# A change to a kernel

A Trainium2 kernel in raw Bass. Each change is traced through the code before it is run; then its result is given, and at the end why.

## The inputs

The reference program's inputs, by name, type and shape:

~~~text
x: float32 [32, 64, 256]
ctx_2048: float32 [32, 64, 256]
mask_BxS2_bf1: bool [32, 64]
L0_xattn_ln1_w: float32 [256]
L0_xattn_ln1_b: float32 [256]
L0_xattn_q_w: float32 [256, 256]
L0_xattn_q_b: float32 [256]
L0_xattn_k_w: float32 [256, 256]
L0_xattn_k_b: float32 [256]
L0_xattn_v_w: float32 [256, 256]
L0_xattn_v_b: float32 [256]
L0_xattn_cproj_w: float32 [256, 256]
L0_xattn_cproj_b: float32 [256]
L0_xattn_ln2_w: float32 [256]
L0_xattn_ln2_b: float32 [256]
L0_xattn_fc_w: float32 [256, 1024]
L0_xattn_fc_b: float32 [1024]
L0_xattn_proj_w: float32 [1024, 256]
L0_xattn_proj_b: float32 [256]
~~~

## The kernel

This version passes the check below. Parts that the changes do not touch are left out, as marked.

~~~python
from contextlib import ExitStack
import numpy as np
import concourse.bass as bass
from concourse import mybir
F32 = mybir.dt.float32
F32R = mybir.dt.float32r
BF16 = mybir.dt.bfloat16
U8 = mybir.dt.uint8
ALU = mybir.AluOpType
ACT = mybir.ActivationFunctionType
AX = mybir.AxisListType
P = 128
B, S, D, H = 32, 64, 256, 16
HD = D // H
INNER = 4 * D
N = B * S
KC = D // P
MB = INNER // P
GT = 256
TT = GT // P
G = N // GT
# ... lines 22 to 25 left out
MASKED = -(2.0 ** 100)
PARTS = 3
Q_SLOTS = (0, 0, 0, 1, 1, 2)
K_SLOTS = (0, 1, 2, 0, 1, 0)
MASK_ROW = HD * len(Q_SLOTS)
# ... lines 31 to 37 stand in the diff
def head_pos(h):
    return (h % 8) * 2 + h // 8
class Group:
    def __init__(self, j, c):
        self.j, self.c = j, c
        self.slot = c % 2
    def count(self, per_group, k=0):
        const = per_group * self.c + k
        if isinstance(self.j, int):
            return 2 * per_group * self.j + const
        return self.j * (2 * per_group) + const
    def loads(self, per_load, before=0):
        const = per_load * (self.c // 2 + 1 - before)
        if isinstance(self.j, int):
            return per_load * self.j + const
        return self.j * per_load + const
    def start(self):
        return self.count(GT)
def wait(eng, sem, value):
    if isinstance(value, int) and value <= 0:
        return
    eng.wait_ge(sem, value)
def build(nc, x, ctx_t, mask, cols, cproj_b, proj_b, q_w, k_w, v_w, cproj_w, fc_w, proj_w, out):
# ... lines 61 to 63 left out
    out_rows = out.rearrange("(t p) d -> p t d", p=P)
    with ExitStack() as stack:
# ... lines 66 to 72 left out
        w_raw = {n: sb(f"w_raw_{n}", [P, KC, D]) for n in names}
        w_hi = {n: sb(f"w_hi_{n}", [P, KC, D], F32R) for n in names}
        w_lo = {n: sb(f"w_lo_{n}", [P, KC, D], F32R) for n in names}
        fc_raw = sb("fc_raw", [P, KC, INNER])
        fc_hi = sb("fc_hi", [P, KC, INNER], F32R)
        fc_lo = sb("fc_lo", [P, KC, INNER], F32R)
        proj_raw = sb("proj_raw", [P, MB, D])
        proj_hi = sb("proj_hi", [P, MB, D], F32R)
        proj_lo = sb("proj_lo", [P, MB, D], F32R)
        col = sb("col", [P, N_COLS])
        q_bias = sb("q_bias", [P, KC])
        fc_bias = sb("fc_bias", [P, MB])
# ... lines 85 to 124 left out
        hb = [sb(f"hb{s}", [P, TT, D]) for s in range(2)]
# ... lines 126 to 140 left out
        bank5 = psum("bank5", [P, 2, 256])
# ... lines 142 to 144 left out
        w_loaded = {n: sem(f"w_loaded_{n}") for n in ("q", "k", "v", "c", "fc", "proj")}
# ... lines 146 to 150 left out
        q_stacked = [sem(f"q_stacked{s}") for s in range(2)]
        k_stacked = [sem(f"k_stacked{s}") for s in range(2)]
        stored = [sem(f"stored{s}") for s in range(2)]
# ... lines 154 to 158 left out
        stacks_set = [sem(f"stacks_set{s}") for s in range(2)]
# ... lines 160 to 162 left out
        w_high = sem("w_high")
        w_split = sem("w_split")
        bias_summed = sem("bias_summed")
        bias_ready = sem("bias_ready")
# ... lines 167 to 172 left out
        shifted = sem("shifted")
# ... lines 174 to 177 left out
        mlp_made = sem("mlp_made")
        k_lead = sem("k_lead")
        k_second = sem("k_second")
        q_lead = sem("q_lead")
        q_second = sem("q_second")
# ... lines 183 to 203 left out
        k_left = sem("k_left")
        q_left = sem("q_left")
# ... lines 206 to 212 left out
        y_made = sem("y_made")
        ctx_high = sem("ctx_high")
        ctx_split = sem("ctx_split")
        rs1_made = sem("rs1_made")
        rs2_made = sem("rs2_made")
        xb_made = sem("xb_made")
        hb_made = sem("hb_made")
        k_third = sem("k_third")
        q_third = sem("q_third")
        o_split = sem("o_split")
        block = stack.enter_context(nc.Block())
        def set_stack(eng, s, stacks, word):
            eng.memset(stacks[s][MASK_ROW:P, :, :].rearrange("p h t -> p (h t)").bitcast(F32), word) \
               .then_inc(stacks_set[s], 1)
        def first_full(c):
            return c.c == 0 and isinstance(c.j, int)
        def late(g):
            return isinstance(g.j, int) and g.count(1) >= G - 2
        def fc_bank(g, m):
            return (bank5, bank6)[m % 2] if late(g) else (bank4, bank5)[m % 2]
        def mlp_out(g, t):
# ... lines 234 to 253 stand in the diff
                for k in range(PARTS):
                    sp.wait_ge(made[k], g.count(1, 1))
                    for n in range(len(slots)):
                        if slots[n] == k:
                            sp.dma_start(stacks[g.slot][HD * n:HD * (n + 1), :, :]
                                         .rearrange("r (h m) t -> r h (m t)", m=KC),
                                         part[name, k][:].rearrange("p m t -> p (m t)")) \
                              .then_inc(stacked[g.slot], 16)
            def stack_mask(g):
                sp.dma_start(k_stack[g.slot][MASK_ROW:MASK_ROW + 1, :, :],
                             mask_row[0:1, bass.ds(g.start(), GT)].unsqueeze(1).broadcast_to([1, H, GT])) \
                  .then_inc(k_stacked[g.slot], 16)
            def stack_k(g):
                stack_up(g, "k", K_SLOTS, k_stack, k_stacked, (k_lead, k_second, k_third))
            def stack_q(g):
                stack_up(g, "q", Q_SLOTS, q_stack, q_stacked, (q_lead, q_second, q_third))
            def first_step(a):
                stack_k(a)
                sp.wait_ge(stacks_set[0], 1)
# ... lines 273 to 296 stand in the diff
                sp.dma_start(x_in[g.slot][:], x_rows[:, bass.ds(g.count(TT), TT), :]).then_inc(x_loaded[g.slot], 16)
            def load_ctx(g):
                wait(sp, ctx_split, g.count(1, -1))
                sp.dma_start(ctx_in[g.slot][:],
                             ctx_v[:, :, bass.ds(g.start(), GT)]).then_inc(ctx_loaded[g.slot], 16)
            def load_w(name, dst, w):
                sp.dma_start(dst[:], w.rearrange("(k p) n -> p k n", p=P)).then_inc(w_loaded[name], 16)
            load_ctx(Group(0, 0))
            load_w("k", w_raw["k"], k_w)
            load_x(Group(0, 0))
            load_w("v", w_raw["v"], v_w)
            sp.dma_start(col[:], cols[:, :]).then_inc(col_loaded, 16)
            load_w("q", w_raw["q"], q_w)
            sp.dma_start(mask_u8[:], mask.rearrange("(a n) -> a n", a=1)).then_inc(mask_loaded, 16)
            load_w("c", w_raw["c"], cproj_w)
            sp.dma_start(cb_rows[:], cproj_b.rearrange("(a n) -> a n", a=1).broadcast_to([P, D])).then_inc(rows_loaded, 16)
            load_w("fc", fc_raw, fc_w)
            sp.dma_start(pb_rows[:], proj_b.rearrange("(a n) -> a n", a=1).broadcast_to([P, D])).then_inc(rows_loaded, 16)
            load_ctx(Group(0, 1))
# ... lines 316 to 332 stand in the diff
        def _(pool):
            gp = nc.gpsimd
            gp.memset(ident[:], 0.0).then_inc(idents_zeroed, 1)
            gp.memset(ident_b[:], 0.0).then_inc(idents_zeroed, 1)
            gp.memset(power[:], -0.5)
# ... lines 338 to 348 left out
            def rest_of_ctx(a):
                pool.wait_ge(ctx_loaded[a.slot], a.loads(16))
                wait(pool, v_made, a.count(1))
                pool.wait_ge(ctx_high, a.count(1, 1))
                gp.tensor_tensor(ctx_lo[:], ctx_in[a.slot][:], ctx_hi[:].bitcast(F32),
                                 ALU.subtract).then_inc(ctx_split, 1)
            def scale_1(a):
                pool.wait_ge(var1_made, a.count(1, 1))
                wait(pool, z_made, a.count(1))
                gp.tensor_tensor(rs1[:], ve1[:], power[:], ALU.pow).then_inc(rs1_made, 1)
            def x_and_bias(a):
                pool.wait_ge(x_loaded[a.slot], a.loads(16))
                wait(pool, hid_made, a.count(2, -2))
# ... lines 362 to 410 stand in the diff
                if not (isinstance(g.j, int) and g.c == 0):
                    wait(pool, stacked[before.slot], before.loads(per_load))
                gp.tensor_tensor(part[n, 2][:], rest[n][:], part[n, 1][:], ALU.subtract).then_inc(made, 1)
            def row_scale(g, p):
                pool.wait_ge(var2_made, g.count(2, p + 1))
                gp.tensor_tensor(rs2[:, p:p + 1], ve2[:, p:p + 1], power[:, 0:1], ALU.pow).then_inc(rs2_made, 1)
            def keep_hidden(g, p):
                pool.wait_ge(hid_made, g.count(2, p + 1))
                if p == 0:
                    wait(pool, y_made, g.count(1, -1))
                gp.tensor_tensor(hb[g.slot][:, p, :], hid[:, p, :], pb_rows[:], ALU.add).then_inc(hb_made, 1)
            def rest_of_o(g, p):
# ... lines 423 to 429 stand in the diff
            def fetch_table(func):
                sc.activation(table_scratch[:], power[0:1, 0:1], func)
            def lead(g, n, made, bank, bias, stacked, per_load, first):
                act.wait_ge(made, g.count(1, 1))
                before = Group(g.j, g.c - 1)
                if not (isinstance(g.j, int) and g.c == 0):
                    wait(act, stacked[before.slot], before.loads(per_load))
                for m in range(KC):
                    last = sc.activation(part[n, 0][:, m, :], bank[:, m, :], ACT.Identity, bias=bias[:, m:m + 1])
                last.then_inc(first, 1)
            def second(g, n, left, made):
                act.wait_ge(left, g.count(1, 1))
                sc.copy(part[n, 1][:], rest[n][:]).then_inc(made, 1)
            def keep_maxima(g, p):
                act.wait_ge(n_turned, g.count(2, p + 1))
                wait(act, shifted, g.count(4, 2 * p))
                sc.copy(n_t[:], n_t_ps).then_inc(n_kept, 1)
            def exp(g, p):
                wait(act, weighed, g.count(2, p - 1))
                for s in range(2):
                    act.wait_ge(shifted, g.count(4, 2 * p + s + 1))
                    sc.activation(probs[p][:, 4 * s:4 * s + 4, :, :],
                                  scores[:, s, :].rearrange("p (h b q) -> p h b q", h=4, b=2),
                                  ACT.Exp, scale=SCALE).then_inc(exped, 1)
            def o_lead(g, p):
                act.wait_ge(o_made, g.count(2, p + 1))
                wait(act, projected, g.count(2, p))
                sc.copy(o_hi[:], o[:]).then_inc(o_high, 1)
            def chunk(g, m):
                act.wait_ge(fc_made, g.count(4, m + 1))
                for h in range(2):
                    last = sc.activation(gelu[:, 2 * m + h, :], fc_bank(g, m)[:, h, :], ACT.Gelu_apprx_tanh,
                                         bias=fc_bias[:, 2 * m + h:2 * m + h + 1])
                last.then_inc(gelued, 1)
            def high(dst, src, count):
                sc.copy(dst[:], src[:]).then_inc(count, 1)
            def high_of_ctx(a):
                act.wait_ge(ctx_loaded[a.slot], a.loads(16))
                wait(act, v_made, a.count(1))
                high(ctx_hi, ctx_in[a.slot], ctx_high)
            def high_of_z2(c):
                act.wait_ge(z2_turned, c.count(1, 1))
                wait(act, fc_made, c.count(4))
                high(z2_hi, bank0, z2_high)
            def keep_even_v(a, zeroed=False):
# ... lines 475 to 477 left out
                wait(act, weighed, a.count(2, -2))
                for par in range(2):
                    last = sc.copy(
                        v_bd[a.slot][S * par:S * par + S, :, :, par, :]
# ... lines 482 to 484 left out
            def high_of_z(a):
                act.wait_ge(z_turned, a.count(1, 1))
                wait(act, q_made, a.count(1))
                high(z_hi, bank1, z_high)
            def lead_k(a):
# ... lines 490 to 495 stand in the diff
                high_of_ctx(a)
                act.wait_ge(w_loaded["q"], 16)
                act.wait_ge(col_loaded, 16)
                for k in range(KC):
                    w1 = col[:, COLS["ln1_w"] + k:COLS["ln1_w"] + k + 1]
                    last = sc.activation(w_hi["q"][:, k, :], w_raw["q"][:, k, :], ACT.Copy, scale=w1)
                last.then_inc(w_high, 1)
                act.wait_ge(w_loaded["v"], 16)
# ... lines 504 to 575 stand in the diff
            def rest_of_w(name, count):
                dve.wait_ge(w_high, count)
                ve.tensor_tensor(w_lo[name][:], w_raw[name][:], w_hi[name][:].bitcast(F32),
                                 ALU.subtract).then_inc(w_split, 1)
            def carry_wait():
                ve.memset(wait_carrier[:], 0.0)
            def maxima(g, p):
                dve.wait_ge(scored, g.count(2, p + 1))
                ve.reduce_max(mx[:], scores[:, :, :].rearrange("p s (h k) -> p (s h) k", k=S),
                              AX.X).then_inc(maxed, 1)
                dve.wait_ge(maxed, g.count(2, p + 1))
                wait(dve, n_turned, g.count(2, p))
                ve.tensor_scalar(n_parts[:, 0, :], mx[:], -1.0, None, ALU.mult).then_inc(n_lead, 1)
                dve.wait_ge(n_lead, g.count(2, p + 1))
                ve.scalar_tensor_tensor(n_rest[:], mx[:], -1.0, n_parts[:, 0, :],
                                        ALU.mult, ALU.subtract).then_inc(n_left, 1)
                dve.wait_ge(n_left, g.count(2, p + 1))
                ve.tensor_copy(n_parts[:, 1, :], n_rest[:]).then_inc(n_second, 1)
                dve.wait_ge(n_second, g.count(2, p + 1))
                ve.tensor_tensor(n_parts[:, 2, :], n_rest[:], n_parts[:, 1, :], ALU.subtract).then_inc(n_split, 1)
            def hidden(g, p):
# ... lines 597 to 599 left out
                wait(dve, hb_made, g.count(2, p - 1))
                ve.tensor_tensor(hid[:, p, :], bank[:, 0, :], xb[g.slot][:, p, :], ALU.add).then_inc(hid_made, 1)
                dve.wait_ge(hid_made, g.count(2, p + 1))
                ve.bn_stats(st2[:, p, :], hid[:, p, :]).then_inc(st2_made, 1)
            def variance2(g, p):
                dve.wait_ge(st2_made, g.count(2, p + 1))
                carry_wait()
                ve.bn_aggr(mv2[:, p, :], st2[:, p, :]).then_inc(mv2_made, 1)
                dve.wait_ge(mv2_made, g.count(2, p + 1))
                ve.tensor_scalar(ve2[:, p:p + 1], mv2[:, p, 1:2], EPS, None, ALU.add).then_inc(var2_made, 1)
            def normal2(g, p):
                dve.wait_ge(rs2_made, g.count(2, p + 1))
                wait(dve, z2_turned, g.count(1))
                ve.tensor_scalar(z2[:, p, :], hid[:, p, :], mv2[:, p, 0:1], rs2[:, p:p + 1],
                                 ALU.subtract, ALU.mult).then_inc(z2_made, 1)
# ... lines 615 to 621 left out
            def outputs(g, p):
# ... lines 623 to 627 left out
            def output(c):
                dve.wait_ge(mlp_made, c.count(1, 1))
                dve.wait_ge(hb_made, c.count(2, 2))
                wait(dve, stored[c.slot], c.loads(16, before=1))
                ve.tensor_tensor(y[c.slot][:], (bank4 if late(c) else bank6)[:], hb[c.slot][:], ALU.add).then_inc(y_made, 1)
            def parts_of(g, m):
# ... lines 634 to 639 left out
            def stats1(a):
                dve.wait_ge(x_loaded[a.slot], a.loads(16))
                for t in range(TT):
                    last = ve.bn_stats(st1[:, t, :], x_in[a.slot][:, t, :])
                last.then_inc(st1_made, 1)
            def variance1(a):
# ... lines 646 to 652 left out
            def normal1(a):
# ... lines 654 to 659 left out
            def left_k(a):
                left(a, "k", k_lead, bank0, col[:, COLS["k_b"]:COLS["k_b"] + KC], k_third, k_left)
            def left_q(a):
                left(a, "q", q_lead, bank1, q_bias, q_third, q_left)
            def keep_odd_v(a):
# ... lines 665 to 672 left out
            def rest_of_z(a):
                dve.wait_ge(z_high, a.count(1, 1))
                wait(dve, q_made, a.count(1))
                ve.tensor_tensor(z_lo[:], bank1[:], z_hi[:].bitcast(F32), ALU.subtract).then_inc(z_split, 1)
            def rest_of_ctx(a):
                dve.wait_ge(ctx_high, a.count(1, 1))
                wait(dve, v_made, a.count(1))
                ve.tensor_tensor(ctx_lo[:], ctx_in[a.slot][:], ctx_hi[:].bitcast(F32),
                                 ALU.subtract).then_inc(ctx_split, 1)
            def rest_of_z2(c):
                dve.wait_ge(z2_high, c.count(1, 1))
                wait(dve, fc_made, c.count(4))
                ve.tensor_tensor(z2_lo[:], bank0[:], z2_hi[:].bitcast(F32), ALU.subtract).then_inc(z2_split, 1)
            def first_step(a):
# ... lines 687 to 693 left out
                ve.memset(ones_bd[:], 0.0).then_inc(ones_zeroed, 1)
                dve.wait_ge(ones_zeroed, 1)
                for w in range(2):
                    ve.memset(ones_bd[S * w:S * w + S, w, :], 1.0).then_inc(ones_ready, 1)
                normal1(a)
                dve.wait_ge(w_high, 2)
                for k in range(KC):
                    w1 = col[:, COLS["ln1_w"] + k:COLS["ln1_w"] + k + 1]
                    last = ve.scalar_tensor_tensor(w_lo["q"][:, k, :], w_raw["q"][:, k, :], w1,
                                                   w_hi["q"][:, k, :].bitcast(F32), ALU.mult, ALU.subtract)
                last.then_inc(w_split, 1)
                left_k(a)
                rest_of_z(a)
                rest_of_w("v", 3)
                dve.wait_ge(bias_summed, 1)
                ve.tensor_tensor(q_bias[:], bank7[:, 0, 0, 0:KC], col[:, COLS["q_b"]:COLS["q_b"] + KC],
                                 ALU.add).then_inc(bias_ready, 1)
# ... lines 711 to 804 stand in the diff
            def three_pass(out_ap, a_hi, a_lo, b_hi, b_lo, first, last):
                mm(out_ap, a_hi, b_hi, start=first, stop=False, skip_group_check=True)
                mm(out_ap, a_lo, b_hi, start=False, stop=False, skip_group_check=True)
                return mm(out_ap, a_hi, b_lo, start=False, stop=last, skip_group_check=True)
            def by_feature(bank, name, r_hi, r_lo):
                for m in range(KC):
                    cols_m = slice(P * m, P * m + P)
                    for k in range(KC):
                        last = three_pass(bank[:, m, :], w_hi[name][:, k, cols_m], w_lo[name][:, k, cols_m],
# ... lines 814 to 820 left out
            def score(g, p):
                wait(pe, exped, g.count(4, 2 * p))
# ... lines 823 to 888 left out
            def make_v(a, t):
# ... lines 890 to 900 left out
            def turn_z(a):
                pe.wait_ge(z_made, a.count(1, 1))
                wait(pe, hid_made, a.count(2, -3))
                turn(bank1, z).then_inc(z_turned, 1)
# ... lines 905 to 907 left out
            def make_q(a):
                pe.wait_ge(z_split, a.count(1, 1))
                by_feature(bank1, "q", z_hi, z_lo).then_inc(q_made, 1)
# ... lines 911 to 917 left out
            def first_step(a):
# ... lines 919 to 930 left out
                pe.wait_ge(w_loaded["c"], 16)
# ... lines 932 to 935 left out
                last.then_inc(bias_summed, 1)
            def first_score(g):
                pe.wait_ge(k_stacked[g.slot], g.loads(16 * LOADS_K))
                pe.wait_ge(q_stacked[g.slot], g.loads(16 * LOADS_Q))
# ... lines 940 to 947 left out
            def mlp_chunks(c, chunks):
                for m in chunks:
                    pe.wait_ge(g_split, c.count(4, m + 1))
                    for t in range(TT):
                        last = mlp(c, m, t)
                return last
            def share_of_fc_bias(blocks):
# ... lines 955 to 984 stand in the diff
                project(b, 1, a)
                pe.wait_ge(w_split, 7)
            def full_step(a, b, c):
                turn_maxima(b, 0)
                if not first_full(c):
                    make_k(a)
                shift(b, 0)
                make_v(a, 0)
# ... lines 993 to 997 left out
                pe.wait_ge(k_left, a.count(1, 1))
# ... lines 999 to 1016 left out
                mlp_chunks(c, (2, 3)).then_inc(mlp_made, 1)
            def last_attention(b, c):
# ... lines 1019 to 1026 left out
                shift(b, 1)
                pe.wait_ge(y_made, c.count(1))
                fc_chunk(c, 1)
                weigh(b, 1)
                for m in (2, 3):
# ... lines 1032 to 1040 stand in the diff
                pe.wait_ge(z2_split, c.count(1, 1))
                for m in range(FC_CHUNKS):
                    if m >= 2:
                        pe.wait_ge(gelued, c.count(4, m - 1))
                    fc_chunk(c, m)
                pe.wait_ge(y_made, c.count(1))
                for t in range(TT):
                    for m in range(FC_CHUNKS):
# ... lines 1049 to 1064 stand in the diff
    from concourse.bass_utils import run_bass_kernel_spmd
    def by_partition(name):
        return np.asarray(inputs["L0_xattn_" + name]).reshape(-1, P).T
    def head_minor(w):
        halves = w.reshape(*w.shape[:-1], KC, P // HD, HD)
# ... lines 1070 to 1089 left out
~~~

## The check

Each version is built for the chip and then run in the instruction-level simulator with its race detector on. The run must end, and the outputs must be finite and agree with the reference within bounds. A version can fail by a data race, a semaphore race, a deadlock, NaN or inf, wrong values, a read of memory that it has not written, or a refusal by the build. The simulator fills memory that was never written with NaN and refuses most reads of bytes that still belong to an earlier tile. The race detector takes semaphore waits and drains, with what follows from them, as order. Queue order serves between TensorE's matmuls and transposes, except in the row-tile case below; on another engine it does not order a compute instruction's write after an earlier compute instruction's read, whatever the distance. It also counts as data races, when nothing orders them, two engines on one PSUM bank and 32-partition quadrant, reads included; two matmuls from different row tiles of one tiling mode into one bank and quadrant; and two Pool instructions in which different Q7 cores both read or both write the same 16 partitions, the cores being counted from each operand's start partition. A wait on an engine's compute instruction covers its earlier compute instructions. Most reads of SBUF or PSUM bytes last written under another tensor's name are refused, padding included.

## Change 1, to the kernel above

~~~diff
--- before.py
+++ after.py
@@ -31,7 +31,6 @@
 LOADS_Q = len(Q_SLOTS)
 LOADS_K = len(K_SLOTS) + 1
 FC_CHUNKS = MB // 2
-LOOPED = False
 PAIR_OF_ONES = float(np.array([0x3F803F80], np.uint32).view(np.float32)[0])
 COLS = {"ln1_w": 0, "ln1_b": 2, "q_b": 4, "k_b": 6, "v_b": 8, "ln2_w": 10, "ln2_b": 12, "fc_b": 14}
 N_COLS = 14 + MB
@@ -234,20 +233,17 @@
             if late(g) and g.count(1) == G - 1 and t:
                 return bank7[:, 0, :, :].rearrange("p k t -> p (k t)")
             return (bank4 if late(g) else bank6)[:, t, :]
-        def run_steps(eng, first_step, step, first=3, last=G - 2):
+        def run_steps(eng, first_step, second_step, full_step, last_attention, last_mlp):
             first_step(Group(0, 0))
-            step(Group(0, 1), Group(0, 0), None)
-            for i in range(1, first):
-                step(Group(0, i + 1), Group(0, i), Group(0, i - 1))
-            if LOOPED:
-                with eng.Fori(0, (last - first + 1) // 2) as j:
-                    for c in range(2):
-                        step(Group(j, c + first + 1), Group(j, c + first), Group(j, c + first - 1))
-            else:
-                for i in range(first, last + 1):
-                    step(Group(0, i + 1), Group(0, i), Group(0, i - 1))
-            for i in range(last + 1, G + 1):
-                step(Group(0, i + 1) if i + 1 < G else None, Group(0, i) if i < G else None, Group(0, i - 1))
+            second_step(Group(0, 1), Group(0, 0))
+            for i in range(2, 2 + (G - 3) % 2):
+                full_step(Group(0, i + 1), Group(0, i), Group(0, i - 1))
+            start = 2 + (G - 3) % 2
+            with eng.Fori(0, (G - 1 - start) // 2) as j:
+                for c in range(2):
+                    full_step(Group(j, start + c + 1), Group(j, start + c), Group(j, start + c - 1))
+            last_attention(Group(0, G - 1), Group(0, G - 2))
+            last_mlp(Group(0, G - 1))
         @block.sync
         def _(sp):
             def stack_up(g, name, slots, stacks, stacked, made):
@@ -273,24 +269,25 @@
                 sp.wait_ge(mask_ready, 1)
                 stack_mask(a)
                 stack_q(a)
-            def step(a, b, c, ahead=True):
-                if a is not None:
-                    if c is None:
-                        sp.wait_ge(stacks_set[1], 2)
-                    wait(sp, shifted, a.count(4, -4))
-                    stack_mask(a)
-                    stack_k(a)
-                    if ahead:
-                        load_x(Group(a.j, a.c + 1))
-                        load_ctx(Group(a.j, a.c + 1))
-                    stack_q(a)
-                if c is not None and b is not None:
-                    sp.wait_ge(y_made, c.count(1, 1))
-                    sp.dma_start(out_rows[:, bass.ds(c.count(TT), TT), :], y[c.slot][:]).then_inc(stored[c.slot], 16)
-                if b is None:
-                    for t in range(TT):
-                        sp.wait_ge(y_made, c.count(1, 1 + t))
-                        sp.dma_start(out_rows[:, c.count(TT, t), :], y[c.slot][:, t, :]).then_inc(stored[c.slot], 16)
+            def second_step(a, b):
+                stack_k(a)
+                sp.wait_ge(stacks_set[1], 1)
+                stack_mask(a)
+                load_x(Group(0, 2))
+                load_ctx(Group(0, 2))
+                stack_q(a)
+            def store(c):
+                sp.wait_ge(y_made, c.count(1, 1))
+                sp.dma_start(out_rows[:, bass.ds(c.count(TT), TT), :], y[c.slot][:]).then_inc(stored[c.slot], 16)
+            def full_step(a, b, c, ahead=True):
+                sp.wait_ge(shifted, a.count(4, -4))
+                stack_mask(a)
+                stack_k(a)
+                if ahead:
+                    load_x(Group(a.j, a.c + 1))
+                    load_ctx(Group(a.j, a.c + 1))
+                stack_q(a)
+                store(c)
             def load_x(g):
                 wait(sp, z_made, g.count(1, -1))
                 wait(sp, xb_made, g.count(1, -1))
@@ -316,17 +313,16 @@
             load_x(Group(0, 1))
             load_w("proj", proj_raw, proj_w)
             first_step(Group(0, 0))
-            step(Group(0, 1), Group(0, 0), None)
-            if LOOPED:
-                with sp.Fori(0, (G - 4) // 2) as j:
-                    for c in range(2):
-                        step(Group(j, c + 2), Group(j, c + 1), Group(j, c))
-            else:
-                for i in range(1, G - 3):
-                    step(Group(0, i + 1), Group(0, i), Group(0, i - 1))
-            for i in range(G - 3, G + 1):
-                step(Group(0, i + 1) if i + 1 < G else None, Group(0, i) if i < G else None, Group(0, i - 1),
-                     ahead=i + 2 < G)
+            second_step(Group(0, 1), Group(0, 0))
+            with sp.Fori(0, (G - 4) // 2) as j:
+                for c in range(2):
+                    full_step(Group(j, c + 3), Group(j, c + 2), Group(j, c + 1))
+            full_step(Group(0, G - 1), Group(0, G - 2), Group(0, G - 3), ahead=False)
+            store(Group(0, G - 2))
+            last = Group(0, G - 1)
+            for t in range(TT):
+                sp.wait_ge(y_made, last.count(1, 1 + t))
+                sp.dma_start(out_rows[:, last.count(TT, t), :], y[last.slot][:, t, :]).then_inc(stored[last.slot], 16)
             sp.wait_ge(stored[0], 16 * (G // 2))
             sp.wait_ge(stored[1], 16 * (G // 2 - 1 + TT))
         @block.gpsimd
@@ -362,49 +358,59 @@
                 gp.tensor_tensor(xb[a.slot][:], x_in[a.slot][:],
                                  c_bias[:].unsqueeze(1).broadcast_to([P, TT, D]), ALU.add).then_inc(xb_made, 1)
             def set_stacks(s, before):
-                pool.wait_ge(before, 1 + s)
+                pool.wait_ge(before, 1)
                 set_stack(gp, s, k_stack, 0.0)
                 set_stack(gp, s, q_stack, PAIR_OF_ONES)
                 pool.wait_ge(stacks_set[s], 2)
+            def third_k(a):
+                third(a, "k", k_second, k_stacked, 16 * LOADS_K, k_third)
+            def third_q(a):
+                third(a, "q", q_second, q_stacked, 16 * LOADS_Q, q_third)
             def first_step(a):
                 set_select()
                 pool.wait_ge(idents_ready, 2)
                 scale_1(a)
                 set_stacks(0, rs1_made)
-                third(a, "k", k_second, k_stacked, 16 * LOADS_K, k_third)
+                third_k(a)
                 gp.memset(v_bd[0][:], 0.0).then_inc(v_zeroed, 1)
+                scale_1(Group(0, 1))
                 gp.memset(v_bd[1][:], 0.0).then_inc(v_zeroed, 1)
-                third(a, "q", q_second, q_stacked, 16 * LOADS_Q, q_third)
-            def step(a, b, c):
-                if a is not None:
-                    if c is not None and not first_full(c):
-                        rest_of_ctx(a)
-                    scale_1(a)
-                if c is None:
-                    set_stacks(1, rs1_made)
-                    pool.wait_ge(bias_ready, 2)
-                    x_and_bias(b)
-                if c is not None:
-                    if b is not None:
-                        row_scale(c, 0)
-                        row_scale(c, 1)
-                    keep_hidden(c, 0)
-                    keep_hidden(c, 1)
-                if a is not None:
-                    third(a, "k", k_second, k_stacked, 16 * LOADS_K, k_third)
-                    x_and_bias(a)
-                if b is not None and c is not None:
-                    rest_of_o(b, 0)
-                if a is not None:
-                    third(a, "q", q_second, q_stacked, 16 * LOADS_Q, q_third)
-                if b is not None:
-                    if c is None:
-                        rest_of_o(b, 0)
-                        rest_of_ctx(Group(0, 2))
-                    rest_of_o(b, 1)
-                if b is not None and a is None:
-                    row_scale(b, 0)
-                    row_scale(b, 1)
+                third_q(a)
+                set_stacks(1, q_third)
+            def second_step(a, b):
+                third_k(a)
+                pool.wait_ge(bias_ready, 2)
+                x_and_bias(b)
+                third_q(a)
+                x_and_bias(a)
+                rest_of_o(b, 0)
+                rest_of_ctx(Group(0, 2))
+                rest_of_o(b, 1)
+            def full_step(a, b, c):
+                if not first_full(c):
+                    rest_of_ctx(a)
+                scale_1(a)
+                row_scale(c, 0)
+                row_scale(c, 1)
+                keep_hidden(c, 0)
+                keep_hidden(c, 1)
+                third_k(a)
+                x_and_bias(a)
+                rest_of_o(b, 0)
+                third_q(a)
+                rest_of_o(b, 1)
+            def last_attention(b, c):
+                row_scale(c, 0)
+                row_scale(c, 1)
+                keep_hidden(c, 0)
+                keep_hidden(c, 1)
+                rest_of_o(b, 0)
+                rest_of_o(b, 1)
+                row_scale(b, 0)
+                row_scale(b, 1)
+            def last_mlp(c):
+                keep_hidden(c, 0)
+                keep_hidden(c, 1)
             def third(g, n, second, stacked, per_load, made):
                 pool.wait_ge(second, g.count(1, 1))
                 before = Group(g.j, g.c - 1)
@@ -423,7 +429,7 @@
                 pool.wait_ge(o_high, g.count(2, p + 1))
                 wait(pool, projected, g.count(2, p))
                 gp.tensor_tensor(o_lo[:], o[:], o_hi[:].bitcast(F32), ALU.subtract).then_inc(o_split, 1)
-            run_steps(pool, first_step, step)
+            run_steps(pool, first_step, second_step, full_step, last_attention, last_mlp)
         @block.scalar
         def _(act):
             sc = nc.scalar
@@ -490,6 +496,10 @@
                 lead(a, "k", k_made, bank0, col[:, COLS["k_b"]:COLS["k_b"] + KC], k_stacked, 16 * LOADS_K, k_lead)
             def lead_q(a):
                 lead(a, "q", q_made, bank1, q_bias, q_stacked, 16 * LOADS_Q, q_lead)
+            def second_k(a):
+                second(a, "k", k_left, k_second)
+            def second_q(a):
+                second(a, "q", q_left, q_second)
             def first_step(a):
                 act.wait_ge(w_loaded["k"], 16)
                 high(w_hi["k"], w_raw["k"], w_high)
@@ -504,72 +514,79 @@
                 high(w_hi["v"], w_raw["v"], w_high)
                 lead_k(a)
                 high_of_z(a)
-                second(a, "k", k_left, k_second)
+                second_k(a)
                 act.wait_ge(bias_ready, 1)
                 lead_q(a)
                 high_of_ctx(Group(0, 1))
-                second(a, "q", q_left, q_second)
+                second_q(a)
                 keep_even_v(a, zeroed=True)
+            def second_step(a, b):
+                lead_k(a)
+                high_of_z(a)
+                second_k(a)
+                act.wait_ge(w_loaded["c"], 16)
+                high(w_hi["c"], w_raw["c"], w_high)
+                act.wait_ge(w_loaded["fc"], 16)
+                for k in range(KC):
+                    w2 = col[:, COLS["ln2_w"] + k:COLS["ln2_w"] + k + 1]
+                    sc.activation(fc_hi[:, k, :], fc_raw[:, k, :], ACT.Copy, scale=w2).then_inc(w_high, 1)
+                lead_q(a)
+                second_q(a)
+                act.wait_ge(w_loaded["proj"], 16)
+                high(proj_hi, proj_raw, w_high)
                 act.wait_ge(idents_ready, 2)
-            def step(a, b, c):
-                if a is not None and c is not None and not first_full(c):
+                fetch_table(ACT.Exp)
+                keep_maxima(b, 0)
+                exp(b, 0)
+                keep_even_v(a, zeroed=True)
+                keep_maxima(b, 1)
+                exp(b, 1)
+                o_lead(b, 0)
+                high_of_ctx(Group(0, 2))
+                o_lead(b, 1)
+            def full_step(a, b, c):
+                if not first_full(c):
                     high_of_ctx(a)
-                if b is not None:
-                    fetch_table(ACT.Exp)
-                if c is None:
-                    act.wait_ge(w_loaded["c"], 16)
-                    high(w_hi["c"], w_raw["c"], w_high)
-                    act.wait_ge(w_loaded["fc"], 16)
-                    for k in range(KC):
-                        w2 = col[:, COLS["ln2_w"] + k:COLS["ln2_w"] + k + 1]
-                        sc.activation(fc_hi[:, k, :], fc_raw[:, k, :], ACT.Copy, scale=w2).then_inc(w_high, 1)
-                    lead_k(a)
-                    act.wait_ge(w_loaded["proj"], 16)
-                    high(proj_hi, proj_raw, w_high)
-                if b is not None:
-                    keep_maxima(b, 0)
-                if a is not None and c is not None:
-                    lead_k(a)
-                if b is not None:
-                    exp(b, 0)
-                if a is not None:
-                    high_of_z(a)
-                    second(a, "k", k_left, k_second)
-                if a is None:
-                    high_of_z2(c)
-                if b is not None:
-                    keep_maxima(b, 1)
-                if c is None:
-                    lead_q(a)
-                    second(a, "q", q_left, q_second)
-                elif a is not None:
-                    high_of_z2(c)
-                if b is not None:
-                    exp(b, 1)
-                if c is not None:
-                    fetch_table(ACT.Gelu_apprx_tanh)
-                if a is not None:
-                    keep_even_v(a, zeroed=c is None)
-                if a is not None and c is not None:
-                    lead_q(a)
-                if c is not None:
-                    if first_full(c):
-                        act.wait_ge(bias_ready, 3)
-                    chunk(c, 0)
-                if a is not None and c is not None:
-                    second(a, "q", q_left, q_second)
-                if b is not None:
-                    o_lead(b, 0)
-                if c is not None:
-                    chunk(c, 1)
-                    chunk(c, 2)
-                if c is None:
-                    high_of_ctx(Group(0, 2))
-                if b is not None:
-                    o_lead(b, 1)
-                if c is not None:
-                    chunk(c, 3)
-            run_steps(act, first_step, step)
+                fetch_table(ACT.Exp)
+                keep_maxima(b, 0)
+                lead_k(a)
+                exp(b, 0)
+                high_of_z(a)
+                second_k(a)
+                keep_maxima(b, 1)
+                high_of_z2(c)
+                exp(b, 1)
+                fetch_table(ACT.Gelu_apprx_tanh)
+                keep_even_v(a)
+                lead_q(a)
+                if first_full(c):
+                    act.wait_ge(bias_ready, 3)
+                chunk(c, 0)
+                second_q(a)
+                o_lead(b, 0)
+                chunk(c, 1)
+                chunk(c, 2)
+                o_lead(b, 1)
+                chunk(c, 3)
+            def last_attention(b, c):
+                fetch_table(ACT.Exp)
+                keep_maxima(b, 0)
+                exp(b, 0)
+                high_of_z2(c)
+                keep_maxima(b, 1)
+                exp(b, 1)
+                fetch_table(ACT.Gelu_apprx_tanh)
+                chunk(c, 0)
+                o_lead(b, 0)
+                chunk(c, 1)
+                chunk(c, 2)
+                o_lead(b, 1)
+                chunk(c, 3)
+            def last_mlp(c):
+                high_of_z2(c)
+                for m in range(FC_CHUNKS):
+                    chunk(c, m)
+            run_steps(act, first_step, second_step, full_step, last_attention, last_mlp)
         @block.vector
         def _(dve):
             ve = nc.vector
@@ -711,94 +728,94 @@
                 dve.wait_ge(mask_loaded, 16)
                 ve.tensor_scalar(mask_row[:], mask_u8[:], 1.0, -MASKED, ALU.subtract,
                                  ALU.mult).then_inc(mask_ready, 1)
+                stats1(Group(0, 1))
+                variance1(Group(0, 1))
                 left_q(a)
                 rest_of_ctx(Group(0, 1))
+                normal1(Group(0, 1))
                 dve.wait_ge(v_zeroed, 2)
                 keep_odd_v(a)
                 dve.wait_ge(bias_summed, 2)
                 dve.wait_ge(rows_loaded, 32)
                 ve.tensor_tensor(c_bias[:], bank5[:, 0, :], cb_rows[:], ALU.add).then_inc(bias_ready, 1)
-            def step(a, b, c):
-                if a is not None:
-                    stats1(a)
-                if a is not None:
-                    variance1(a)
-                if c is None:
-                    rest_of_w("c", 4)
-                    for k in range(KC):
-                        w2 = col[:, COLS["ln2_w"] + k:COLS["ln2_w"] + k + 1]
-                        dve.wait_ge(w_high, 5 + k)
-                        ve.scalar_tensor_tensor(fc_lo[:, k, :], fc_raw[:, k, :], w2, fc_hi[:, k, :].bitcast(F32),
-                                                ALU.mult, ALU.subtract).then_inc(w_split, 1)
-                    maxima(b, 0)
-                if c is not None and b is not None:
-                    hidden(c, 1)
-                if a is not None:
-                    normal1(a)
-                if c is not None and b is not None:
-                    variance2(c, 1)
-                if a is not None:
-                    left_k(a)
-                if c is not None and b is not None:
-                    normal2(c, 0)
-                    normal2(c, 1)
-                if a is None:
-                    rest_of_z2(c)
-                if b is None:
-                    output(Group(0, c.c - 1))
-                if c is None:
-                    rest_of_z(a)
-                if b is not None:
-                    maxima(b, 1)
-                if a is not None and c is not None:
-                    rest_of_z(a)
-                if c is None:
-                    left_q(a)
-                if b is not None:
-                    outputs(b, 0)
-                if c is not None and a is not None:
-                    rest_of_z2(c)
-                if a is not None:
-                    keep_odd_v(a)
-                if c is None:
-                    dve.wait_ge(bias_summed, 3)
-                    ve.tensor_tensor(fc_bias[:], bank5[:, 1, 0:MB], col[:, COLS["fc_b"]:COLS["fc_b"] + MB],
-                                     ALU.add).then_inc(bias_ready, 1)
-                    dve.wait_ge(w_high, 7)
-                    ve.tensor_tensor(proj_lo[:], proj_raw[:], proj_hi[:].bitcast(F32),
-                                     ALU.subtract).then_inc(w_split, 1)
-                elif a is not None:
-                    left_q(a)
-                if b is not None and a is None:
-                    outputs(b, 1)
-                if c is not None:
-                    parts_of(c, 0)
-                    parts_of(c, 1)
-                if a is not None:
-                    outputs(b, 1)
-                if c is not None:
-                    parts_of(c, 2)
-                    parts_of(c, 3)
-                if b is not None:
-                    hidden(b, 0)
-                    variance2(b, 0)
-                if a is not None:
-                    maxima(a, 0)
-                if b is not None and a is None:
-                    hidden(b, 1)
-                    variance2(b, 1)
-                    normal2(b, 0)
-                    normal2(b, 1)
-                if c is not None and a is not None:
-                    output(c)
-                if b is None:
-                    dve.wait_ge(stored[c.slot], c.loads(16, before=1))
-                    for t in range(TT):
-                        dve.wait_ge(mlp_made, c.count(1, 1 + t))
-                        dve.wait_ge(hb_made, c.count(2, 1 + t))
-                        ve.tensor_tensor(y[c.slot][:, t, :], mlp_out(c, t), hb[c.slot][:, t, :],
-                                         ALU.add).then_inc(y_made, 1)
-            run_steps(dve, first_step, step)
+            def second_step(a, b):
+                left_k(a)
+                rest_of_z(a)
+                rest_of_w("c", 4)
+                for k in range(KC):
+                    w2 = col[:, COLS["ln2_w"] + k:COLS["ln2_w"] + k + 1]
+                    dve.wait_ge(w_high, 5 + k)
+                    ve.scalar_tensor_tensor(fc_lo[:, k, :], fc_raw[:, k, :], w2, fc_hi[:, k, :].bitcast(F32),
+                                            ALU.mult, ALU.subtract).then_inc(w_split, 1)
+                left_q(a)
+                maxima(b, 0)
+                dve.wait_ge(w_high, 7)
+                ve.tensor_tensor(proj_lo[:], proj_raw[:], proj_hi[:].bitcast(F32), ALU.subtract).then_inc(w_split, 1)
+                keep_odd_v(a)
+                maxima(b, 1)
+                outputs(b, 0)
+                dve.wait_ge(bias_summed, 3)
+                ve.tensor_tensor(fc_bias[:], bank5[:, 1, 0:MB], col[:, COLS["fc_b"]:COLS["fc_b"] + MB],
+                                 ALU.add).then_inc(bias_ready, 1)
+                outputs(b, 1)
+                hidden(b, 0)
+                variance2(b, 0)
+                maxima(a, 0)
+            def full_step(a, b, c):
+                stats1(a)
+                variance1(a)
+                hidden(c, 1)
+                normal1(a)
+                variance2(c, 1)
+                left_k(a)
+                normal2(c, 0)
+                normal2(c, 1)
+                maxima(b, 1)
+                rest_of_z(a)
+                outputs(b, 0)
+                rest_of_z2(c)
+                keep_odd_v(a)
+                left_q(a)
+                parts_of(c, 0)
+                parts_of(c, 1)
+                outputs(b, 1)
+                parts_of(c, 2)
+                parts_of(c, 3)
+                hidden(b, 0)
+                variance2(b, 0)
+                maxima(a, 0)
+                output(c)
+            def last_attention(b, c):
+                hidden(c, 1)
+                variance2(c, 1)
+                normal2(c, 0)
+                normal2(c, 1)
+                rest_of_z2(c)
+                maxima(b, 1)
+                outputs(b, 0)
+                outputs(b, 1)
+                parts_of(c, 0)
+                parts_of(c, 1)
+                hidden(b, 0)
+                variance2(b, 0)
+                parts_of(c, 2)
+                hidden(b, 1)
+                variance2(b, 1)
+                normal2(b, 0)
+                normal2(b, 1)
+                parts_of(c, 3)
+            def last_mlp(c):
+                rest_of_z2(c)
+                output(Group(0, c.c - 1))
+                for m in range(FC_CHUNKS):
+                    parts_of(c, m)
+                dve.wait_ge(stored[c.slot], c.loads(16, before=1))
+                for t in range(TT):
+                    dve.wait_ge(mlp_made, c.count(1, 1 + t))
+                    dve.wait_ge(hb_made, c.count(2, 1 + t))
+                    ve.tensor_tensor(y[c.slot][:, t, :], mlp_out(c, t), hb[c.slot][:, t, :],
+                                     ALU.add).then_inc(y_made, 1)
+            run_steps(dve, first_step, second_step, full_step, last_attention, last_mlp)
         @block.tensor
         def _(pe):
             mm = nc.tensor.matmul
@@ -955,30 +972,31 @@
                 return column_sums(bank5[:, 1, 0:MB], fc_raw, "ln2_b", blocks)
             def second_step(a, b):
                 make_k(a)
+                turn_z(a)
                 pe.wait_ge(w_loaded["fc"], 16)
                 pe.wait_ge(bias_ready, 2)
                 share_of_fc_bias(range(0, MB // 2))
+                make_q(a)
                 pe.wait_ge(stacks_set[0], 2)
                 first_score(b)
                 make_v(a, 0)
                 share_of_fc_bias(range(MB // 2, 3 * MB // 4))
                 turn_maxima(b, 0)
-                make_v(a, 1)
                 pe.wait_ge(select_set, 1 + PARTS)
                 shift(b, 0)
-                turn_z(a)
+                make_v(a, 1)
                 score(b, 1)
                 pe.wait_ge(v_even_kept, 1)
                 pe.wait_ge(v_odd_kept, 1)
                 pe.wait_ge(ones_ready, 2)
                 weigh(b, 0)
                 turn_maxima(b, 1)
-                make_q(a)
                 shift(b, 1)
                 share_of_fc_bias(range(3 * MB // 4, MB)).then_inc(bias_summed, 1)
                 weigh(b, 1)
                 pe.wait_ge(w_split, 4)
                 project(b, 0, a)
+                pe.wait_ge(stacks_set[1], 2)
                 first_score(a)
                 make_k(Group(0, 2))
                 pe.wait_ge(bias_ready, 3)
@@ -1032,9 +1050,10 @@
                     pe.wait_ge(gelued, c.count(4, m - 1))
                     fc_chunk(c, m)
                 project(b, 0, None)
+                mlp_chunks(c, (0,))
                 pe.wait_ge(gelued, c.count(4, 3))
                 project(b, 1, None)
-                mlp_chunks(c, (0, 1, 2))
+                mlp_chunks(c, (1, 2))
                 turn_z2(b)
                 mlp_chunks(c, (3,)).then_inc(mlp_made, 1)
             def last_mlp(c):
@@ -1049,16 +1068,7 @@
                         pe.wait_ge(g_split, c.count(4, m + 1))
                         last = mlp(c, m, t)
                     last.then_inc(mlp_made, 1)
-            def step(a, b, c):
-                if c is None:
-                    second_step(a, b)
-                elif a is not None:
-                    full_step(a, b, c)
-                elif b is not None:
-                    last_attention(b, c)
-                else:
-                    last_mlp(c)
-            run_steps(pe, first_step, step)
+            run_steps(pe, first_step, second_step, full_step, last_attention, last_mlp)
 _INS = ("x", "ctx_t", "mask", "cols", "cproj_b", "proj_b", "q_w", "k_w", "v_w", "cproj_w", "fc_w", "proj_w")
 def kernel(**inputs):
     import concourse.bacc as bacc
~~~

### Trace

1. The diff in order, with G = 2048/256 = 8, TT = 2, KC = 2, FC_CHUNKS = 4.
 - `LOOPED` goes.
 - `run_steps`: takes five functions and issues steps by new indices, with `Fori`.
 - SP: `step` becomes `second_step`, `store`, `full_step`; the stack, load and store order and the trip list are rewritten (`x_loaded`, `ctx_loaded`, `stacked`, `stored`).
 - Pool: `set_stacks` waits for 1, `scale_1(Group(0, 1))` is issued early, and the stacks of slot 1 are set after `q_third`.
 - ACT: step bodies are split; the `idents_ready` wait moves into `second_step`.
 - DVE: `stats1`, `variance1`, `normal1` of group 1 move into `first_step`; `left_q(1)` comes earlier.
 - PE: `turn_z(a)` and `make_q(a)` come earlier (bank1), a `stacks_set[1]` wait is added, and `mlp_chunks` is split in `last_attention`.

2. Early stacks. Is row 96 of `k_stack[1]` written by both the Pool memset and `stack_mask` without order? SP now issues `stack_k(a)` first, which writes rows HD*n to HD*(n+1), at most row 95. The memset covers `MASK_ROW:P`, 96 to 127. Then `sp.wait_ge(stacks_set[1], 1)` comes before `stack_mask(a)`. The k memset is issued first, and any q increment comes after it on the same engine, so value 1 covers the k memset. The PE readers have `pe.wait_ge(stacks_set[1], 2)` before `first_score(a)`. Closed.

3. Pool waits. `set_stacks(0, rs1_made)` needs 1, given by `scale_1(0)`. `set_stacks(1, q_third)` needs 1, given by `third_q(0)` just before it. `scale_1(Group(0, 1))` needs `var1_made` 2, which DVE now gives in `first_step`, and `z_made` 1 from `normal1(0)`, earlier there. `normal1(Group(0, 1))` needs the second `rs1_made`, issued before `third_q(0)`. `third_k(0)` stands ahead of it and needs `k_second`, hence `left_k(0)`, which DVE issues before `stats1(Group(0, 1))`. No cycle appears.

4. Bank1. Can `turn_z(1)` overwrite bank1 while ACT `lead_q(0)` or DVE `left_q(0)` still reads it? `pe.wait_ge(z_made, a.count(1, 1))` is value 2. DVE issues `left_q(a)` before `normal1(Group(0, 1))`, and a wait on a DVE instruction covers its earlier ones. `left_q(0)` is handed `q_lead`, which ACT increments after reading bank1; the body of `left` is left out, so its wait on that semaphore is not visible. On the printed lines the DVE read is ordered. `make_q(1)` then waits `z_split` 2, after `high_of_z(1)` and `rest_of_z(1)` have read bank1. Nothing shown fails.

5. `second_step` cycles. ACT `lead_q(1)` needs `make_q(1)`, which PE issues after half of the fc bias share; that share needs `bias_ready` 2, given at the end of DVE `first_step`. DVE's `dve.wait_ge(w_high, 7)` needs `high(proj_hi, ...)` on ACT, after `second_q(1)`, whose `q_left` comes from `left_q(1)` earlier on DVE. DVE `keep_odd_v(1)` is preceded on PE by `make_v(a, 1)`, before `score(b, 1)`. `high_of_ctx(Group(0, 2))` is placed after `o_lead(b, 0)`, and PE has `weigh(b, 0)` before it needs `make_k(Group(0, 2))`. The printed order can advance to the end of `second_step`.

6. Trips of `run_steps`. Before: i = 1 and 2, then 3 to 6, so the first full step was (a, b, c) = (2, 1, 0). After: (G-3) % 2 = 5 % 2 = 1, so `for i in range(2, 2 + (G - 3) % 2)` is i = 2 only: `full_step(3, 2, 1)`. `start` = 3 and the `Fori` has (8-1-3)//2 = 2 trips: j = 0 gives (4, 3, 2), (5, 4, 3); j = 1 gives (6, 5, 4), (7, 6, 5). Then `last_attention(7, 6)` and `last_mlp(7)`. Where is (2, 1, 0)? `second_step` has a = 1, b = 0, and nothing follows it with i = 1. The setup for it remains: `make_k(Group(0, 2))`, `rest_of_ctx(Group(0, 2))` and the `first_full(c)` tests, which ask for c = 0.

7. Does SP supply the missing trip? Its list is `second_step(Group(0, 1), Group(0, 0))`, then `Fori(0, (G - 4) // 2)`, two trips with `Group(j, c + 3)`: a = 3, 4, 5, 6. Then a = 7 with `ahead=False`. A = 2 is absent here as well, so group 2 is never stacked, group 0 never stored and group 3 never loaded: `load_x(Group(a.j, a.c + 1))` loads 4 when a = 3, and `second_step` loads only 2.

8. Could the engines agree on skipping it and run on to wrong values? The counts are absolute.
 - SP, a = 3: `sp.wait_ge(shifted, a.count(4, -4))` is 4*3-4 = 8. `shifted` counts four per group, as in `exp`; PE has shifted only group 0, so 4.
 - PE, after `second_step`: `full_step(3, 2, 1)` opens with `turn_maxima(2, 0)`, whose body is left out. ACT's part is visible: `keep_maxima(2, 0)` waits `n_turned` `g.count(2, 1)` = 5. PE has turned (0, 0) and (0, 1), and the new call makes at most 3.
 - ACT: `first_full(1)` is false, so `high_of_ctx(3)` comes first and waits `ctx_loaded[1]` at 16*(3//2+1) = 32. Only `load_ctx(Group(0, 1))` has added 16 there.
 - Pool: `rest_of_ctx(3)` waits the same 32.
 - DVE: `stats1(3)` waits `x_loaded[1]` at 32, and only 16 has arrived.

9. Can anything break this? The next load into slot 1 in SP's list is group 5, at a = 4, after the a = 3 step. That step must pass `shifted` 8. Raising it needs PE to shift further groups on maxima from DVE and ACT, both held at their first wait for slot 1. DVE cannot pass `stats1(3)`, so `scored`, `maxed` and `n_split` make no progress; even if PE ran its early matmuls, `shift(2, 0)` could not bring `shifted` from 4 to 8, since it adds two. So SP waits on 8 for ever, ACT, Pool and DVE wait on SP's loads for ever, and no schedule escapes.

10. Remaining places. In `last_attention`, `mlp_chunks(c, (0,))` still waits `g_split` for its chunk, but it is never reached. The two-tile store at the end is never reached either. `Fori` counts with a register j use the printed branch `self.j * (2 * per_group) + const`; with j = 0 this gives the same indices as step 6.

11. The hang after `second_step` is certain on every schedule. Before it, steps 2 to 5 show no race in the printed lines; left-out bodies leave a little room for one. A data race in the reordered bank1 use ranks second, only as a possibility. The forecast is a deadlock: the step for groups (2, 1, 0) is dropped on every engine, and `x_loaded[1]`, `ctx_loaded[1]` and `shifted` never reach the values that group 3 asks for.

Verdict before the run: it deadlocks (chance of passing: 3 in 100).

### Result

The version deadlocked.

~~~text
DeadlockException: Deadlock detected!
simulate(): machine quiescent with 13 timeline(s) still parked — deadlock:
  Core 0: DVE waits for SP, SP waits for PE, PE waits for DVE.
  The program has branches, so an instruction said to be still to come may never run.
  Core 0: DVE is stuck at I-1028 (BNStats, kernel.py:660): x_loaded1 (Sem110) is 16 and must be >= 32. SP I-209 (DMACopy, kernel.py:294) would add 16, but comes 36 instructions after I-3663, where SP is stuck.
  Core 0: SP is stuck at I-3663 (FusedRegOps, just before kernel.py:259): shifted (Sem139) is 4 and must be >= 8. PE I-2007 (Matmult, kernel.py:864) would add 1, but comes 33 instructions after I-1972, where PE is stuck; 15 more instructions would add to i
~~~

## Trying a fix

Steps 6 and 7 found it: `full_step` for groups (2, 1, 0) is missing everywhere. Hence DVE's `x_loaded1` stays 16 of 32, and SP's `shifted` 4 of 8. The message is cut at its end. The repair supplies that step in `run_steps` and in SP's separate list.

~~~diff
--- before.py
+++ after.py
@@ -237,5 +237,5 @@
             first_step(Group(0, 0))
             second_step(Group(0, 1), Group(0, 0))
-            for i in range(2, 2 + (G - 3) % 2):
+            for i in range(1, 2 + (G - 3) % 2):
                 full_step(Group(0, i + 1), Group(0, i), Group(0, i - 1))
             start = 2 + (G - 3) % 2
@@ -315,4 +315,5 @@
             first_step(Group(0, 0))
             second_step(Group(0, 1), Group(0, 0))
+            full_step(Group(0, 2), Group(0, 1), Group(0, 0))
             with sp.Fori(0, (G - 4) // 2) as j:
                 for c in range(2):
~~~

The four compute engines now run i = 1 to 6, and SP takes a = 2 to 7. The a = 2 step asks for `shifted` 4, already reached, loads group 3 and stores group 0, so the absolute counts join up. The printed `full_step` orders match the old ones. The remaining risk is a hidden fault in the `Fori` passes or the reordered `last_attention`, whose banks rest partly on left-out lines; passing remains likely. Chance of passing: 85 in 100.

The patched version passed the check.

The pass confirms that the added trip on both lists ends the hang, and that the looped passes and the reordered `last_attention` hold under the check; the patched version was not run on a chip. The patch cures the fault: it adds no wait beyond those of the step that it restores, and gives up no part of the change. SP only peels one more step before its `Fori`. The two edits ran together, so neither is tested alone.

## Why change 1 failed

The rule comes from the code: each step waits for absolute counts, so a group that is left out leaves them short for every later one. Before the change `range(1, first)` and, in SP's separate list, `range(1, G - 3)` began at i = 1 and issued the step for group 2. A chip (not run) would hang as well: the missing increments are in no instruction that can run.

The trace in hindsight. Steps 6 to 9 decided it, and they hold: the lost trip, and the two waits that no instruction still able to run can satisfy; the increments that the message names stand behind the stuck waits. The result bears out step 5 for DVE, which passed `second_step` and reached `stats1` of group 3. Step 4 leaned on the left-out body of `left`, and step 8 on that of `turn_maxima`. The bank1 race that step 11 ranked second is possible only in unseen lines; the patched version keeps that PE order, and its pass shows that the check finds no such race.

To carry over. When a per-group pipeline is re-indexed into peeled steps and a loop, list the group triples that every engine issues, and check that each group index appears once in each role (as a, as b and as c), and once among the loads and the stores, before trusting waits that use absolute counts.
